# A change to a kernel

A Trainium2 kernel in raw Bass. Each change is traced through the code before it is run; then its result is given, and at the end why.

## The inputs

From the reference program:

~~~python
kernel_name = 'mk_decoder_postln_d2_seqx_r8_77da6e'
~~~

The reference program's inputs, by name, type and shape:

~~~text
x: float32 [32, 64, 512]
ctx_4096: float32 [32, 64, 512]
L0_attn_Wq: float32 [512, 512]
L0_attn_Wk: float32 [512, 128]
L0_attn_Wv: float32 [512, 128]
L0_attn_Wo: float32 [512, 512]
L0_xattn_Wq: float32 [64, 64]
L0_xattn_bq: float32 [64]
L0_xattn_Wk: float32 [64, 64]
L0_xattn_bk: float32 [64]
L0_xattn_Wv: float32 [64, 64]
L0_xattn_bv: float32 [64]
L0_xattn_Wo: float32 [64, 64]
L0_xattn_bo: float32 [64]
L0_ffn_w_gate: float32 [1376, 512]
L0_ffn_w_up: float32 [1376, 512]
L0_ffn_w_down: float32 [512, 1376]
L1_attn_Wq: float32 [4096, 512]
L1_attn_Wk_down: float32 [256, 512]
L1_attn_Wv_down: float32 [256, 512]
L1_attn_Wk_up: float32 [1024, 256]
L1_attn_Wv_up: float32 [1024, 256]
L1_attn_Wo: float32 [512, 4096]
L1_xattn_Wq: float32 [512, 64]
L1_xattn_Wk: float32 [512, 64]
L1_xattn_Wv: float32 [512, 64]
L1_xattn_Wo: float32 [64, 512]
L1_xattn_bo: float32 [64]
L1_xattn_g: float32 [1, 64, 1]
L1_ffn_gate_qweight: int32 [64, 1376]
L1_ffn_gate_scales: float16 [4, 1376]
L1_ffn_gate_zeros: int32 [4, 172]
L1_ffn_up_qweight: int32 [64, 1376]
L1_ffn_up_scales: float16 [4, 1376]
L1_ffn_up_zeros: int32 [4, 172]
L1_ffn_down_qweight: int32 [172, 512]
L1_ffn_down_scales: float16 [11, 512]
L1_ffn_down_zeros: int32 [11, 64]
~~~

## The kernel

This version passes the check below. Parts that the changes do not touch are left out, as marked.

~~~python
from contextlib import ExitStack
import numpy as np
import concourse.bass as bass
from concourse import mybir
ALU = mybir.AluOpType
ACT = mybir.ActivationFunctionType
AX = mybir.AxisListType
F32 = mybir.dt.float32
F16 = mybir.dt.float16
I32 = mybir.dt.int32
RMAX = bass.bass_isa.ReduceOp.max
P = 128
B, S, D = 32, 64, 512
ROWS = B * S
NT = ROWS // P
DC = D // P
# ... lines 17 to 19 left out
SPLIT = 64.0
SPLIT_WIDE = 8.0
def split_high(nc, out, src, factor=SPLIT):
    return nc.scalar.activation(out, src, ACT.Copy, scale=factor)
def split_low(nc, out, src, high, factor=SPLIT):
    return nc.vector.scalar_tensor_tensor(out, src, factor, high, ALU.mult, ALU.subtract)
class Scope:
# ... lines 27 to 31 left out
    def __exit__(self, *a):
        if self.sems and a[0] is None:
# ... lines 34 to 36 left out
    def sb(self, name, shape, dt=F32):
        return self.stack.enter_context(self.nc.sbuf_tensor(f"{self.name}_{name}", shape, dt))
    def ps(self, name, shape, dt=F32):
        return self.stack.enter_context(self.nc.psum_tensor(f"{self.name}_{name}", shape, dt))
    def sem(self, name):
        self.sems.append(self.nc.alloc_semaphore(f"{self.name}_{name}"))
        return self.sems[-1]
# ... lines 44 to 48 left out
class Norm:
# ... lines 50 to 77 left out
    def normed(self, dve, turn):
        dve.wait_ge(self.rstd_ready, turn)
        dve.wait_ge(self.stored, turn * 16)
        self.nc.vector.tensor_scalar(self.xn[:, :], self.y[:, :], self.mv[:, 0:1], self.rstd[:, :],
                                     ALU.subtract, ALU.mult).then_inc(self.xn_ready, 1)
# ... lines 83 to 93 left out
def attention0(nc, x_in, x_out, wq, wk, wv, wo, k):
    NH, HD, NKV = 32, 16, 8
    NQK = (NH + NKV) * HD
    with Scope(nc, "a0") as s:
# ... lines 98 to 103 left out
        NW = D + 2 * NKV * HD
        full = s.sb("full", [P, DC, NW + D])
        w_all = s.sb("w_all", [P, 2, DC, NW + D], F16)
        xt = s.sb("xt", [P, D])
        xres = s.sb("xres", [P, D])
        xT = s.sb("xT", [P, 2, DC, P], F16)
# ... lines 110 to 123 left out
        oT = s.sb("oT", [P, 2, DC, P], F16)
# ... lines 125 to 165 left out
        with s.block() as block:
            @block.sync
            def _(sp):
# ... lines 169 to 173 left out
                sp.dma_start(full[:, :, 0:n], wq.rearrange("(c p) n -> p c n", p=P)).then_inc(weights, 16)
                sp.dma_start(full[:, :, n:n + P], wk.rearrange("(c p) n -> p c n", p=P)).then_inc(weights, 16)
                sp.dma_start(full[:, :, n + P:n + 2 * P], wv.rearrange("(c p) n -> p c n", p=P)).then_inc(weights, 16)
                sp.dma_start(full[:, :, n + 2 * P:], wo.rearrange("(c p) n -> p c n", p=P)).then_inc(weights, 16)
# ... lines 178 to 306 left out
            def _(act):
                def front_x(turn):
                    act.wait_ge(xt_turned, turn)
                    split_high(nc, xT[:, 0, :, :], ps_t[:, :, :]).then_inc(x_high, 1)
# ... lines 311 to 313 left out
                def hold_values(turn, before=True):
# ... lines 315 to 317 left out
                    nc.scalar.activation(v_hold[:, :, :], ps_qkv[:, NQK:NQK + NKV * HD].rearrange("p (g d) -> p g d", d=HD),
                                         ACT.Copy, scale=SPLIT ** -2).then_inc(v_held, 1)
# ... lines 320 to 325 left out
                def exps(turn, before=True):
# ... lines 327 to 329 left out
                    nc.scalar.activation(pr[:, :, :], sc[:, :, :], ACT.Exp, scale=HD ** -0.5).then_inc(exp_ready, 1)
# ... lines 331 to 333 left out
                def keep_attended(turn):
                    act.wait_ge(o_ready, turn)
                    split_high(nc, oT[:, 0, :, :], ps_t[:, :, :]).then_inc(o_high, 1)
# ... lines 337 to 345 left out
                split_high(nc, w_all[:, 0, :, :], full[:, :, :]).then_inc(w_high, 1)
# ... lines 347 to 364 left out
            def _(dve):
                def x_low(turn):
                    dve.wait_ge(x_high, turn)
                    split_low(nc, xT[:, 1, :, :], ps_t[:, :, :], xT[:, 0, :, :]).then_inc(xT_ready, 1)
                def o_low(turn):
                    dve.wait_ge(o_high, turn)
                    split_low(nc, oT[:, 1, :, :], ps_t[:, :, :], oT[:, 0, :, :]).then_inc(oT_ready, 1)
# ... lines 372 to 401 left out
                def centre(turn):
                    dve.wait_ge(mx_ready, turn)
                    nc.vector.tensor_tensor(sc[:, :, :], sc[:, :, :], mx[:, :].unsqueeze(2).broadcast_to([P, NH, S]),
                                            ALU.subtract).then_inc(centred, 1)
# ... lines 406 to 413 left out
                def normalise(turn):
                    dve.wait_ge(xres_in, turn * 16)
                    dve.wait_ge(proj_ready, turn)
                    nc.vector.scalar_tensor_tensor(norm.y[:, :], ps_y[:, :], SPLIT ** -2, xres[:, :], ALU.mult, ALU.add
# ... lines 418 to 423 left out
                nc.vector.tensor_scalar(cos[:, :], cos[:, :], SPLIT ** -2, None, ALU.mult)
                nc.vector.tensor_scalar(sin[:, :], sin[:, :], SPLIT ** -2, None, ALU.mult).then_inc(tables, 1)
                dve.wait_ge(w_high, 1)
                split_low(nc, w_all[:, 1, :, :], full[:, :, :], w_all[:, 0, :, :]).then_inc(w_ready, 1)
# ... lines 428 to 481 left out
class Quant:
# ... lines 483 to 489 left out
        self.step = s.sem(f"{name}_step")
    def get(self, n):
        return self.par[:, n:n + 1]
    def vector(self, nc, dve):
        step, t = self.step, self.tmp
# ... lines 495 to 506 left out
        nc.vector.tensor_scalar(t[:, 2:3], t[:, 1:2], MAGIC, QMAX, ALU.subtract, ALU.min).then_inc(step, 1)
# ... lines 508 to 515 left out
def cross0(nc, x_in, ctx, x_out, w, k, xq):
# ... lines 517 to 523 left out
    with Scope(nc, "c0") as s:
# ... lines 525 to 580 left out
        with s.block() as block:
# ... lines 582 to 619 left out
            def _(pe):
# ... lines 621 to 648 left out
                def attend(turn, n, scored=None, before=True):
                    for p in range(W):
# ... lines 651 to 656 left out
                        if scored is not None:
# ... lines 658 to 684 left out
            def _(act):
# ... lines 686 to 695 left out
                def exps(turn, n):
                    act.wait_ge(centred, turn + 1)
                    act.wait_ge(wide_ready, turn * 4)
                    nc.scalar.activation(pr[:, :, :, :], dots[:, :, :, :], ACT.Exp, scale=HD ** -0.5).then_inc(exp_ready, 1)
# ... lines 700 to 721 left out
            def _(dve):
# ... lines 723 to 732 left out
                def softmax_a(turn):
# ... lines 734 to 737 left out
                    nc.vector.tensor_tensor(dots[:, :, :, :], ps_dots[:, :, :, :],
                                            mx[:, :, :].unsqueeze(2).broadcast_to([P, 4, W, BH]), ALU.subtract
# ... lines 740 to 864 left out
def ffn0(nc, x_in, x_out, w_gate, w_up, w_down, up_scratch, k, xq):
    with Scope(nc, "f0") as s:
# ... lines 867 to 869 left out
        wd = s.sb("wd", [P, 2, IT, D], F16)
        gq, uq, sq, oq = (Quant(s, s, n, NG * IT) for n in ("gate", "up", "silu", "prod"))
        with Scope(nc, "f0w") as sw:
            wgu = sw.sb("wgu", [P, 2, 2, DC, INTER], F16)
# ... lines 874 to 877 left out
def quantise_weights(nc, w_gate, w_up, w_down, k, ident, m_half, inner, wgu, wd, quants):
    BLK = 32
    with Scope(nc, "f0q") as s:
# ... lines 881 to 885 left out
        scale = s.sb("scale", [P, 2, 64])
# ... lines 887 to 891 left out
        step = s.sem("step")
# ... lines 893 to 900 left out
        with s.block() as block:
# ... lines 902 to 927 left out
            def _(dve):
                def piece(n, rows_, width, base, loaded, turn):
# ... lines 930 to 937 left out
                    nc.vector.tensor_scalar(scale[0:rows_, n, 0:nbk], big[0:rows_, 0:nbk], 1.0 / 7.0, 1e-12, ALU.mult,
                                            ALU.max).then_inc(step, 1)
                    dve.wait_ge(step, base + 2)
                    nc.vector.reciprocal(inv[0:rows_, 0:nbk], scale[0:rows_, n, 0:nbk]).then_inc(step, 1)
                    nc.vector.tensor_scalar(scale_out[0:rows_, n, 0:nbk], scale[0:rows_, n, 0:nbk], SPLIT, None, ALU.mult
# ... lines 943 to 945 left out
                def rest(n, rows_, base, turn, src, dst, flat, nbk):
# ... lines 947 to 952 left out
                    nc.vector.tensor_scalar(flat, flat, MAGIC - 8.0, MAGIC, ALU.max, ALU.subtract).then_inc(step, 1)
# ... lines 954 to 968 left out
            def _(pool):
# ... lines 970 to 975 left out
                def low(t, r0, rows_, n):
                    pool.wait_ge(high_kept, t + 1)
                    at = lambda e: wgu[:, e, :, :, bass.ds(r0, rows_)].rearrange("p m c r -> p (m c) r")
                    nc.gpsimd.tensor_tensor(at(1), whole[:, n, 0:2 * DC * P].rearrange("p (c r) -> p c r", r=P)[:, :, 0:rows_],
                                            at(0), ALU.subtract).then_inc(kept, 1)
# ... lines 981 to 983 left out
                with pool.Fori(1, GU // 2) as j:
                    for n in range(2):
                        low(2 * j + n - 2, (2 * j + n - 2) * P, P, n)
                        scaled(n, P, 2 * D, 2 * j + n + 1)
                low(GU - 3, (GU - 3) * P, P, 0)
                scaled(0, LAST, 2 * D, GU)
                low(GU - 2, (GU - 2) * P, P, 1)
                scaled(1, P, INTER, GU + 1)
                low(GU - 1, (GU - 1) * P, LAST, 0)
                for d in range(DN):
# ... lines 994 to 998 left out
                    nc.gpsimd.tensor_tensor(wd[:, 1, 0:IT - 1, cols], whole[:, t % 2, 0:(IT - 1) * P].rearrange("p (i r) -> p i r", r=P),
                                            wd[:, 0, 0:IT - 1, cols], ALU.subtract)
                    nc.gpsimd.tensor_tensor(wd[0:LAST, 1, IT - 1, cols], whole[0:LAST, t % 2, (IT - 1) * P:IT * P],
                                            wd[0:LAST, 0, IT - 1, cols], ALU.subtract).then_inc(kept, 1)
# ... lines 1003 to 1027 left out
            def _(act):
                def gate_up_piece(n, r0, rows_, turn):
                    act.wait_ge(turned, turn + 2)
                    act.wait_ge(kept, turn)
                    at = lambda b: b[:, n, 0:2 * DC * P].rearrange("p (c r) -> p c r", r=P)[:, :, 0:rows_]
                    nc.scalar.copy(at(whole), at(ps))
# ... lines 1034 to 1050 left out
def gate_up(nc, x_in, up_scratch, ident, xq, wgu, inner, gq, uq, sq):
    SIG = 65536.0
    RU, RT = 4, 3
    with Scope(nc, "f0g") as s:
# ... lines 1055 to 1057 left out
        xqT = s.sb("xqT", [P, 2, DC, ROWS], F16)
        up = s.sb("up", [P, RU, D])
        ps_t = s.ps("ps_t", [P, 2, DC, P])
        ps_w = s.ps("ps_w", [P, 4, D])
# ... lines 1062 to 1084 left out
        with s.block() as block:
# ... lines 1086 to 1101 left out
            def _(pe):
# ... lines 1103 to 1111 left out
                for m, done, kept in ((0, gate_done, gate_kept), (1, up_done, up_kept)):
                    with pe.Fori(0, NG) as g:
                        for it in range(IT):
# ... lines 1115 to 1118 left out
                            for c, a, b in products:
                                mm = pe.matmul(ps_w[0:r, bank, :], wgu[:, a, m, c, it * P:it * P + r],
# ... lines 1121 to 1124 left out
            def _(act):
                with act.Fori(0, NT // 2) as j:
                    for n in range(2):
                        turn = 2 * j + n + 1
                        act.wait_ge(x_turned, turn + 2)
                        split_high(nc, xqT[:, 0, :, bass.ds((turn - 1) * P, P)], ps_t[:, n, :, :]).then_inc(x_high, 1)
                with act.Fori(0, NG) as g:
                    for it in range(IT):
                        r = tile_rows(it)
                        act.wait_ge(gate_done, g * IT + it + 1)
                        nc.scalar.activation(inner[0:r, it, bass.ds(g * D, D)], ps_w[0:r, it % 2, :], ACT.Copy,
                                             scale=SPLIT ** -2).then_inc(gate_kept, 1)
                with act.Fori(0, NG) as g:
                    for it in range(IT):
# ... lines 1139 to 1143 left out
                        nc.scalar.activation(up[0:r, it % RU, :], ps_w[0:r, 2 + it % 2, :], ACT.Copy,
                                             scale=SPLIT ** -2).then_inc(up_kept, 1)
                        act.wait_ge(g_ready, u + 1)
                        before = max((x for x in range(IT) if x % RT == it % RT and x < it), default=None)
                        if before is None:
                            before = max(x for x in range(IT) if x % RT == it % RT) - IT
                        act.wait_ge(silu_ready, u - (it - before) + 1 + RT)
                        nc.scalar.activation(th[0:r, it % RT, :], inner[0:r, it, bass.ds(g * D, D)], ACT.Tanh,
                                             scale=0.5).then_inc(th_ready, 1)
            @block.vector
            def _(dve):
                def low(turn, n):
                    dve.wait_ge(x_high, turn)
                    at = bass.ds((turn - 1) * P, P)
                    split_low(nc, xqT[:, 1, :, at], ps_t[:, n, :, :], xqT[:, 0, :, at]).then_inc(xqT_ready, 1)
                def rounded(turn, n, j):
# ... lines 1160 to 1165 left out
                    nc.vector.tensor_scalar(xr[:, n, :], xr[:, n, :], MAGIC, xq.get(0), ALU.subtract, ALU.mult
# ... lines 1167 to 1169 left out
                with dve.Fori(0, NT // 2 - 1) as j:
                    rounded(2 * j + 2, 1, j)
                    low(2 * j + 1, 0)
                    rounded(2 * j + 3, 0, j + 1)
                    low(2 * j + 2, 1)
                rounded(NT, 1, NT // 2 - 1)
                low(NT - 1, 0)
                low(NT, 1)
# ... lines 1178 to 1188 left out
                with dve.Fori(0, NG) as g:
# ... lines 1190 to 1192 left out
                    def first(it):
# ... lines 1194 to 1200 left out
                        nc.vector.tensor_scalar(part, part, MAGIC, gq.get(0)[0:r], ALU.subtract, ALU.mult).then_inc(g_ready, 1)
# ... lines 1202 to 1215 left out
                    for it in range(IT):
                        first(it)
# ... lines 1218 to 1250 left out
def product(nc, up_scratch, inner, uq, sq, oq):
# ... lines 1252 to 1254 left out
    with Scope(nc, "f0p") as s:
        up = s.sb("up", [P, BUFS, ROWS])
        both = s.sb("both", [P, 1])
# ... lines 1258 to 1272 left out
        with s.block() as block:
# ... lines 1274 to 1288 left out
            def _(act):
                def round_gate(it, r):
                    nc.scalar.activation(gate(it, r), gate(it, r), ACT.Identity, bias=magic[0:r, 0:1], scale=sq.get(1)[0:r]
                                         ).then_inc(g_rounded, 1)
                def round_up(n, it, r, loads):
                    wait_apart(act, up_in[n], loads * 16, held)
                    nc.scalar.activation(up[0:r, n, :], up[0:r, n, :], ACT.Identity, bias=magic[0:r, 0:1],
                                         scale=uq.get(1)[0:r]).then_inc(u_rounded, 1)
                def scale_gate(it, r):
# ... lines 1298 to 1300 left out
                    nc.scalar.activation(gate(it, r), gate(it, r), ACT.Copy, scale=both[0:r, :]).then_inc(g_ready, 1)
# ... lines 1302 to 1322 left out
            def _(dve):
# ... lines 1324 to 1331 left out
                def multiply(n, it, r):
                    dve.wait_ge(g_ready, it + 1)
                    dve.wait_ge(u_clipped, it + 1)
                    nc.vector.scalar_tensor_tensor(gate(it, r), up[0:r, n, :], MAGIC, gate(it, r), ALU.subtract, ALU.mult
# ... lines 1336 to 1364 left out
def down0(nc, x_in, x_out, inner, wd, oq, m_half):
    with Scope(nc, "f0d") as s:
        xres = s.sb("xres", [P, D])
        o = s.sb("o", [P, 2, IT, P])
        op = s.sb("op", [P, 2, 2, IT, P], F16)
        scale = s.sb("scale", [P, 1])
# ... lines 1371 to 1379 left out
        with s.block() as block:
# ... lines 1381 to 1403 left out
            def _(dve):
                def round_(turn, n):
# ... lines 1406 to 1411 left out
                    nc.vector.tensor_scalar(o[:, n, :, :], o[:, n, :, :], MAGIC, scale[:, :], ALU.subtract, ALU.mult
                                            ).then_inc(o_rounded, 1)
                def finish(turn, n):
                    dve.wait_ge(xres_in, turn * 16)
                    dve.wait_ge(y_done, turn + 2)
                    nc.vector.scalar_tensor_tensor(norm.y[:, :], ps_y[:, n, :], 1.0 / (SPLIT * SPLIT_WIDE), xres[:, :],
                                                   ALU.mult, ALU.add).then_inc(norm.y_ready, 1)
                    norm.vector(dve, turn)
                nc.vector.tensor_scalar(scale[:, :], oq.get(0), SPLIT_WIDE, None, ALU.mult).then_inc(scale_ready, 1)
# ... lines 1421 to 1444 left out
            def _(pool):
                def low(turn, n):
                    pool.wait_ge(o_high, turn)
                    nc.gpsimd.tensor_tensor(op[:, n, 1, :, :], o[:, n, :, :], op[:, n, 0, :, :], ALU.subtract).then_inc(o_ready, 1)
                low(1, 0)
                low(2, 1)
                with pool.Fori(0, NT // 2 - 1) as j:
                    norm.root(pool, 2 * j + 1, m_half)
                    low(2 * j + 3, 0)
                    norm.root(pool, 2 * j + 2, m_half)
                    low(2 * j + 4, 1)
                norm.root(pool, NT - 1, m_half)
                norm.root(pool, NT, m_half)
NH1, NKV1, HD1, LAT = 32, 8, 128, 32
STEP = 256
NS = ROWS // STEP
def latent1(nc, x_in, x_out, w, lat_scratch, k):
    with Scope(nc, "a1") as s:
        ident = s.sb("ident", [P, P])
        wq = s.sb("wq", [P, 2, DC, NH1 * HD1], F16)
        wo = s.sb("wo", [P, 2, NH1, D], F16)
        wku = s.sb("wku", [P, 2, NKV1 * HD1])
        wvu = s.sb("wvu", [P, 2, NKV1 * HD1])
        latents(nc, x_in, w, lat_scratch, k, ident, (wq, wo, wku, wvu))
        attend1(nc, x_in, x_out, lat_scratch, k, ident, (wq, wo, wku, wvu))
def latents(nc, x_in, w, lat_scratch, k, ident, weights):
    PIECE = 2048
    with Scope(nc, "l1") as s:
# ... lines 1473 to 1510 left out
        with s.block() as block:
# ... lines 1512 to 1558 left out
            def _(act):
                def split(m):
                    act.wait_ge(piece_in[m % 2], 16 * (m // 2 + 1))
                    split_high(nc, pieces[m][1][0], stage[:, m % 2, :]).then_inc(high_ready, 1)
# ... lines 1563 to 1578 left out
                    ins.then_inc(moved_act, 1)
                    for m in range(per_group * g + 2, per_group * (g + 1)):
                        split(m)
            @block.vector
            def _(dve):
                def split(m):
                    dve.wait_ge(high_ready, m + 1)
                    split_low(nc, pieces[m][1][1], stage[:, m % 2, :], pieces[m][1][0]).then_inc(low_ready, 1)
                for g in range(NG):
                    split(per_group * g)
                    split(per_group * g + 1)
                    if g >= 2:
                        dve.wait_ge(stored[g % 2], 16 * (g // 2))
                    for t in (1, 3):
                        dve.wait_ge(c_done, 4 * g + t + 1)
                        ins = move(nc.vector.tensor_copy, t, g % 2)
                    ins.then_inc(moved_dve, 1)
                    for m in range(per_group * g + 2, per_group * (g + 1)):
                        split(m)
                dve.wait_ge(low_ready, len(pieces))
def attend1(nc, x_in, x_out, lat_scratch, k, ident, weights):
    G, R = NKV1, NH1 // NKV1
    BB = STEP // S
    USES = 2 + 4 + 3 * G
    with Scope(nc, "m1") as s:
        causal = s.sb("causal", [P, S])
        m_half = s.sb("m_half", [P, 1])
        xt = s.sb("xt", [P, 2, D])
        xres = s.sb("xres", [P, 2, D])
        xT = s.sb("xT", [P, 2, DC, STEP], F16)
# ... lines 1609 to 1616 stand in the diff
        ident16 = s.sb("ident16", [P, P], F16)
        mx = s.sb("mx", [P, 2 * BB])
        sm = s.sb("sm", [P, 2 * BB])
        rs = s.sb("rs", [P, 2 * BB])
        pT = s.sb("pT", [P, 2, 2, 2, P], F16)
        aT = s.sb("aT", [P, 2, R, BB, S], F16)
        norm = Norm(nc, s, ahead=2)
        ps_w = s.ps("ps_w", [P, 2, D])
        ps_s = s.ps("ps_s", [P, 2, BB, S])
        ps_p = s.ps("ps_p", [P, 2, 2, 2, P], F16)
        ps_o = s.ps("ps_o", [P, 2, BB // 2, R * S])
        ps_y = s.ps("ps_y", [P, 2, D])
        consts = s.sem("consts")
        xt_in = s.sem("xt_in")
        xres_in = s.sem("xres_in")
        lat_in = s.sem("lat_in")
        w_done = s.sem("w_done")
        w_kept = s.sem("w_kept")
        scores_ready = s.sem("scores_ready")
        masked = s.sem("masked")
        mx_ready = s.sem("mx_ready")
        centred = s.sem("centred")
        exp_ready = s.sem("exp_ready")
        sum_ready = s.sem("sum_ready")
        inv_ready = s.sem("inv_ready")
        ident16_ready = s.sem("ident16_ready")
# ... lines 1643 to 1651 stand in the diff
        x_high = s.sem("x_high")
        a_high = s.sem("a_high")
        aT_ready = s.sem("aT_ready")
        used = s.sem("used")
        wq, wo, wku, wvu = weights
        def first_use(g):
            return 2 if g == 0 else 9 + 3 * (g - 1)
        with s.block() as block:
            @block.sync
            def _(sp):
                sp.dma_start(causal[:, :], k["causal"]).then_inc(consts, 16)
                sp.dma_start(m_half[:, :], k["m_half"]).then_inc(consts, 16)
                def pair(dram, i):
                    return dram[bass.ds(i * STEP, STEP), :].rearrange("(t p) n -> p t n", p=P)
                sp.dma_start(xt[:, :, :], pair(x_in, 0)).then_inc(xt_in, 16)
                sp.dma_start(lat[:, :, :], lat_scratch[:, :, 0:STEP]).then_inc(lat_in, 16)
                sp.dma_start(xres[:, :, :], pair(x_in, 0)).then_inc(xres_in, 16)
                def stores(i):
                    for t in range(2):
                        norm.store(sp, x_out, 2 * i + t, 2 * i + t + 1)
                def load_xt(i):
                    sp.wait_ge(w_done, (i - 1) * USES + 2)
                    sp.dma_start(xt[:, :, :], pair(x_in, i)).then_inc(xt_in, 16)
                def load_lat(i):
                    sp.wait_ge(w_done, i * USES)
                    sp.dma_start(lat[:, :, :], lat_scratch[:, :, bass.ds(i * STEP, STEP)]).then_inc(lat_in, 16)
                load_xt(1)
                with sp.Fori(0, NS - 2) as i:
                    load_lat(i + 1)
                    load_xt(i + 2)
                    stores(i)
                    sp.dma_start(xres[:, :, :], pair(x_in, i + 1)).then_inc(xres_in, 16)
                load_lat(NS - 1)
                stores(NS - 2)
                sp.dma_start(xres[:, :, :], pair(x_in, NS - 1)).then_inc(xres_in, 16)
                stores(NS - 1)
                sp.wait_ge(norm.stored, 16 * (NT + 1))
            @block.tensor
            def _(pe):
                def bank(i, n):
                    pe.wait_ge(w_kept, i * USES + n + 1)
                    return ps_w[:, n % 2, :]
# ... lines 1694 to 1708 left out
                def queries(i, g, rp):
                    if g == 0 and rp == 0:
                        pe.wait_ge(w_kept, i * USES + 4)
                    b = bank(i, first_use(g) + rp)
                    for r in range(2):
                        h = R * g + 2 * rp + r
                        products = [(c, *parts) for c in range(DC) for parts in PARTS]
                        for c, m, n in products:
                            mm = pe.matmul(b[:, r * STEP:(r + 1) * STEP], wq[:, m, c, h * HD1:(h + 1) * HD1],
                                           xT[:, n, c, :], start=(c, m, n) == products[0], stop=(c, m, n) == products[-1])
                    mm.then_inc(w_done, 1)
                def keys(i, g):
                    if g == 0:
                        pe.wait_ge(lat_in, 16 * i + 16)
                    b = bank(i, first_use(g) + 2)
                    for f in range(2):
                        mm = pe.matmul(b[:, 0:STEP], wku[:, f, g * HD1:(g + 1) * HD1], lat[:, f, :],
                                       start=f == 0, stop=f == 1)
                    mm.then_inc(w_done, 1)
                def scores(i, g):
                    pe.wait_ge(w_kept, i * USES + first_use(g) + 3 + 2)
                    for bb in range(BB):
                        for rp in range(2):
                            mm = pe.matmul(ps_s[:, rp, bb, :],
                                           qT[:, g % 2, bb, 2 * rp:2 * rp + 2, :].rearrange("p r q -> p (r q)"),
                                           kT[:, g % 2, bb * S:(bb + 1) * S], start=True, stop=True)
                    mm.then_inc(scores_ready, 1)
                def turn_probs(unit):
                    pe.wait_ge(probs_split, unit)
                    for e in range(2):
                        for t in range(2):
                            for rp in range(2):
                                mm = pe.transpose(ps_p[:, e, t, rp, :], pr_parts[:, e, BB * rp + 2 * t:BB * rp + 2 * t + 2, :]
                                                  .rearrange("p b k -> p (b k)"), ident16[:, :])
# ... lines 1743 to 1754 stand in the diff
                def output(i, g, unit):
                    pe.wait_ge(aT_ready, 2 * unit)
                    if g == 0:
                        pe.wait_ge(norm.y_ready, 2 * i + 2)
                    for t in range(2):
                        products = [(r, *parts) for r in range(R) for parts in PARTS]
                        for r, m, n in products:
                            mm = pe.matmul(ps_y[:, t, :], aT[:, m, r, 2 * t:2 * t + 2, :].rearrange("p b q -> p (b q)"),
                                           wo[:, n, R * g + r, :], start=g == 0 and (r, m, n) == products[0],
                                           stop=g == G - 1 and (r, m, n) == products[-1])
                    mm.then_inc(used, 1)
                def step(i, more=True):
                    for g in range(G):
                        unit = i * G + g + 1
                        if g < G - 1:
                            queries(i, g + 1, 0)
                        elif more:
                            turn_x(i + 1)
                        if g > 0:
                            output(i, g - 1, unit - 1)
                        turn_probs(unit)
                        if g < G - 1:
                            queries(i, g + 1, 1)
                            keys(i, g + 1)
                        elif more:
                            queries(i + 1, 0, 0)
                            queries(i + 1, 0, 1)
                            keys(i + 1, 0)
                        attend(i, g, unit)
                        if g < G - 1:
                            scores(i, g + 1)
                        elif more:
                            scores(i + 1, 0)
                            values(i + 1)
                    output(i, G - 1, unit)
                pe.wait_ge(ident16_ready, 1)
                turn_x(0)
                queries(0, 0, 0)
                queries(0, 0, 1)
                keys(0, 0)
                scores(0, 0)
                values(0)
                with pe.Fori(0, NS - 1) as i:
                    step(i)
                step(NS - 1, more=False)
            @block.scalar
            def _(act):
                def keep(i, n, dst, src, scale=1.0):
                    act.wait_ge(w_done, i * USES + n + 1)
                    nc.scalar.activation(dst, src(ps_w[:, n % 2, :]), ACT.Copy, scale=scale).then_inc(w_kept, 1)
                def keep_x(i):
                    for t in range(2):
                        act.wait_ge(w_done, i * USES + t + 1)
                        split_high(nc, xT[:, 0, :, t * P:(t + 1) * P], ps_w[:, t, :].rearrange("p (c r) -> p c r", c=DC)
                                   ).then_inc(x_high, 1)
# ... lines 1810 to 1819 stand in the diff
                def keep_keys(i, g):
                    keep(i, first_use(g) + 2, kT[:, g % 2, :], lambda b: b[:, 0:STEP])
                def exps(unit):
                    act.wait_ge(centred, unit)
                    nc.scalar.activation(pr[:, :, :], sc[:, :, :], ACT.Exp, scale=HD1 ** -0.5).then_inc(exp_ready, 1)
                def step(i, more=True):
                    for g in range(G):
                        unit = i * G + g + 1
                        if g > 0:
                            exps(unit)
                        if g < G - 1:
                            keep_queries(i, g + 1, 0)
                        elif more:
                            keep_x(i + 1)
                        act.wait_ge(probs_ready, unit)
                        nc.scalar.copy(pr_parts[:, 0, :, :], pr[:, :, :]).then_inc(probs_high, 1)
                        act.wait_ge(turned, unit)
                        nc.scalar.copy(pT[:, :, :, :, :].rearrange("p e t r q -> p (e t r q)"),
                                       ps_p[:, :, :, :, :].rearrange("p e t r q -> p (e t r q)")).then_inc(pT_ready, 1)
                        if g < G - 1:
                            keep_queries(i, g + 1, 1)
                            keep_keys(i, g + 1)
                        elif more:
                            keep_queries(i + 1, 0, 0)
                            keep_queries(i + 1, 0, 1)
                            keep_keys(i + 1, 0)
                        act.wait_ge(o_done, unit)
                        act.wait_ge(used, unit)
                        for e in range(2):
                            split_high(nc, aT[:, 0, :, e::2, :].rearrange("p r t q -> p t r q"),
                                       ps_o[:, e, :, :].rearrange("p t (r q) -> p t r q", r=R), 1 / SPLIT).then_inc(a_high, 1)
                    if more:
                        keep_values(i + 1, 0)
                        exps(unit + 1)
                        keep_values(i + 1, 1)
                act.sem_inc(w_kept, 2)
                keep_x(0)
                keep_queries(0, 0, 0)
                keep_queries(0, 0, 1)
                keep_keys(0, 0)
                keep_values(0, 0)
                exps(1)
                keep_values(0, 1)
                with act.Fori(0, NS - 1) as i:
                    step(i)
                step(NS - 1, more=False)
            @block.vector
            def _(dve):
                nc.vector.tensor_copy(ident16[:, :], ident[:, :]).then_inc(ident16_ready, 1)
                dve.sem_inc(norm.stored, 16)
                dve.sem_inc(norm.y_ready, 2)
# ... lines 1871 to 1877 stand in the diff
                    dve.wait_ge(masked, unit)
                    nc.vector.tensor_reduce(mx[:, :], sc[:, :, :], AX.X, ALU.max).then_inc(mx_ready, 1)
# ... lines 1880 to 1885 stand in the diff
                    nc.vector.reciprocal(rs[:, :], sm[:, :]).then_inc(inv_ready, 1)
# ... lines 1887 to 1892 stand in the diff
                        split_low(nc, xT[:, 1, :, t * P:(t + 1) * P], ps_w[:, t, :].rearrange("p (c r) -> p c r", c=DC),
                                  xT[:, 0, :, t * P:(t + 1) * P]).then_inc(w_kept, 1)
                def attended_low(unit):
                    for e in range(2):
                        dve.wait_ge(a_high, 2 * unit - 1 + e)
                        for t in range(BB // 2):
                            ins = split_low(nc, aT[:, 1, :, 2 * t + e, :], ps_o[:, e, t, :].rearrange("p (r q) -> p r q", r=R),
                                            aT[:, 0, :, 2 * t + e, :], 1 / SPLIT)
                        ins.then_inc(aT_ready, 1)
                def finish(i):
                    dve.wait_ge(xres_in, 16 * i + 16)
                    dve.wait_ge(used, i * G + G + 1)
                    for t in range(2):
                        nc.vector.scalar_tensor_tensor(norm.y[:, :], ps_y[:, t, :], SPLIT ** -2, xres[:, t, :], ALU.mult, ALU.add
# ... lines 1907 to 1919 stand in the diff
                    softmax((NS - 1) * G + g + 1)
                attended_low(NS * G)
                finish(NS - 1)
                norm.end(dve)
            @block.gpsimd
            def _(pool):
                def probs_low(unit):
# ... lines 1927 to 1956 stand in the diff
    NP2 = 4
    NB = D // P
    with Scope(nc, "c1") as s:
        ident = s.sb("ident", [P, P])
        m_half = s.sb("m_half", [P, 1])
        seqs = s.sb("seqs", [P, 2])
        w2 = s.sb("w2", [P, 2, D])
        wv = s.sb("wv", [P, NP2, S])
        wo = s.sb("wo", [P, NP2, S])
        wvo = s.sb("wvo", [S, 8, S])
        bo_g = s.sb("bo_g", [P, 2])
        xt = s.sb("xt", [P, D])
        ct = s.sb("ct", [P, D])
        ctT = s.sb("ctT", [P, NB, P])
        xres = s.sb("xres", [P, D])
        qd = s.sb("qd", [P, NB, D])
        qs = s.sb("qs", [P, 2, NB, D])
        qmx = s.sb("qmx", [P, NB, 8])
        qsm = s.sb("qsm", [P, NB, 8])
        qrs = s.sb("qrs", [P, NB, 8])
        kmx = s.sb("kmx", [P, NP2])
        ksm = s.sb("ksm", [P, NP2])
        krs = s.sb("krs", [P, NP2])
        ek = s.sb("ek", [P, NP2, D])
        ekT = s.sb("ekT", [P, NB, D])
        sums = s.sb("sums", [S, D])
        m = s.sb("m", [P, NP2, S])
        qT = s.sb("qT", [P, NP2, D])
        fo = s.sb("fo", [P, D])
# ... lines 1986 to 1992 left out
        ps_w = s.ps("ps_w", [P, 4, D])
# ... lines 1994 to 2035 left out
        with s.block() as block:
# ... lines 2037 to 2065 left out
            def _(pe):
                def queries(seq, b, n):
                    at = slice(64 * b, 64 * b + 64)
                    pe.wait_ge(ek_ready, 4 * seq + n + 1)
                    pe.matmul(ps_w[:, n, :], xt[at, n * P:(n + 1) * P], w2[at, 0, :], start=True, stop=True
                              ).then_inc(q_done, 1)
                def keys(seq, b, n):
                    at = slice(64 * b, 64 * b + 64)
                    pe.wait_ge(q_centred, 4 * seq + n + 1)
                    pe.matmul(ps_w[:, n, :], w2[at, 1, n * P:(n + 1) * P], ct[at, :], start=True, stop=True
# ... lines 2076 to 2148 left out
                for h in range(8):
                    at = slice(S * (h % 2), S * (h % 2) + S)
                    mm = pe.matmul((ps_a, ps_f)[h % 2][0:S, h // 2 * S:h // 2 * S + S], wv[at, h // 2, :], wo[at, h // 2, :],
# ... lines 2152 to 2177 left out
            def _(act):
# ... lines 2179 to 2181 left out
                def exp_keys(seq, n):
                    act.wait_ge(kmx_ready, 4 * seq + n + 1)
                    nc.scalar.activation(ek[:, n, :], ps_w[:, n, :], ACT.Exp, bias=kmx[:, n:n + 1],
# ... lines 2185 to 2237 left out
            def _(dve):
                def centre_queries(seq, n):
                    dve.wait_ge(q_done, 4 * seq + n + 1)
                    src = ps_w[:, n, :].rearrange("p (h d) -> p h d", h=8)
                    nc.vector.tensor_reduce(qmx[:, n, :], src, AX.X, ALU.max).then_inc(qmx_ready, 1)
                    dve.wait_ge(qmx_ready, 4 * seq + n + 1)
                    nc.vector.tensor_tensor(qd[:, n, :].rearrange("p (h d) -> p h d", h=8), src,
                                            qmx[:, n, :].unsqueeze(2).broadcast_to([P, 8, S]), ALU.subtract
                                            ).then_inc(q_centred, 1)
                def key_max(seq, n):
                    dve.wait_ge(k_done, 4 * seq + n + 1)
                    nc.vector.tensor_reduce(kmx[:, n:n + 1], ps_w[:, n, :], AX.X, ALU.max, negate=True).then_inc(kmx_ready, 1)
# ... lines 2250 to 2346 left out
def ffn1(nc, x_in, out, w, k):
    with Scope(nc, "f1") as s:
        ident = s.sb("ident", [P, P])
        m_half = s.sb("m_half", [P, 1])
        wg = s.sb("wg", [P, 2, DC, INTER], F16)
        wu = s.sb("wu", [P, 2, DC, INTER], F16)
        wd = s.sb("wd", [P, 2, IT, D], F16)
        unpack(nc, w, k, ident, m_half, (wg, wu, wd))
        swiglu(nc, x_in, out, ident, m_half, wg, wu, wd)
def unpack(nc, w, k, ident, m_half, weights):
    with Scope(nc, "f1u") as s:
# ... lines 2358 to 2361 left out
        scale = s.sb("scale", [P, 2, IT * D], F16)
        full = s.sb("full", [P, 2, IT * D])
# ... lines 2364 to 2373 left out
        with s.block() as block:
            @block.sync
            def _(sp):
# ... lines 2377 to 2379 left out
                for i, (name, kt, n) in enumerate(mats):
# ... lines 2381 to 2391 left out
                    sp.dma_start(scale[:, b, 0:kt * n], ss).then_inc(w_in[b], 16)
# ... lines 2393 to 2400 left out
            def _(dve):
                dve.wait_ge(consts, 48)
                count = [0, 0]
                for i, (name, kt, n) in enumerate(mats):
# ... lines 2405 to 2408 left out
                    for r, lo, hi in parts:
                        qp = q[0:r, b, lo:hi]
                        last = nc.vector.tensor_scalar(qp, qp, nibble[0:r, :], 15, ALU.logical_shift_right, ALU.bitwise_and)
                    last.then_inc(q_ready, 1)
                    zv = z[:, 0:kt * n].rearrange("p (m j) -> p m j", j=8)
                    for j in range(8):
                        last = nc.vector.tensor_scalar(zv[:, :, j], zeros[:, b, 0:kt * n // 8], 4 * j, 15,
                                                       ALU.logical_shift_right, ALU.bitwise_and)
                    last.then_inc(z_ready, 1)
# ... lines 2418 to 2421 left out
                    for r, lo, hi in parts:
                        out = full[0:r, b, lo:hi]
                        last = nc.vector.scalar_tensor_tensor(out, q[0:r, b, lo:hi], 1.0, z[0:r, lo:hi], ALU.subtract,
                                                              ALU.subtract)
                    last.then_inc(diff, 1)
                    dve.wait_ge(diff, i + 1)
                    for r, lo, hi in parts:
                        out = full[0:r, b, lo:hi]
                        last = nc.vector.scalar_tensor_tensor(out, out, SPLIT, scale[0:r, b, lo:hi], ALU.mult, ALU.mult)
                    last.then_inc(done, 1)
                dve.wait_ge(high_ready, 3)
                for i, r, lo, hi in list(pieces())[2:]:
                    ins = nc.vector.tensor_tensor(part(i, 1, r, lo, hi), full[0:r, i % 2, lo:hi], part(i, 0, r, lo, hi),
                                                  ALU.subtract)
# ... lines 2436 to 2438 left out
            def _(act):
                for i, r, lo, hi in pieces():
                    act.wait_ge(done, i + 1)
                    ins = nc.scalar.copy(part(i, 0, r, lo, hi), full[0:r, i % 2, lo:hi])
# ... lines 2443 to 2445 left out
            def _(pool):
                for i, r, lo, hi in list(pieces())[:2]:
                    pool.wait_ge(high_ready, i + 1)
                    nc.gpsimd.tensor_tensor(part(i, 1, r, lo, hi), full[0:r, i % 2, lo:hi], part(i, 0, r, lo, hi),
                                            ALU.subtract).then_inc(low_ready, 1)
def swiglu(nc, x_in, out, ident, m_half, wg, wu, wd):
    with Scope(nc, "f1m") as s:
        xt = s.sb("xt", [P, 4, D])
        xres = s.sb("xres", [P, 4, D])
        xT = s.sb("xT", [P, 2, DC, D], F16)
# ... lines 2456 to 2458 left out
        h = s.sb("h", [P, 2, IT, D], F16)
        y16 = s.sb("y16", [P, 2, D], F16)
# ... lines 2461 to 2479 left out
        with s.block() as block:
# ... lines 2481 to 2530 left out
            def _(act):
                act.sem_inc(y_kept, 2)
                with act.Fori(0, NG) as g:
                    for t in range(4):
                        act.wait_ge(x_turned, 4 * g + t + 1)
                        split_high(nc, xT[:, 0, :, t * P:(t + 1) * P], ps_t[:, t % 2, :, :]).then_inc(x_high, 1)
                    def h_part(it):
# ... lines 2538 to 2541 left out
                        split_high(nc, h[0:r, 0, it, :], hf[0:r, it % 2, :], SPLIT_WIDE).then_inc(h_high, 1)
                    for it in range(IT):
                        r = tile_rows(it)
                        act.wait_ge(g_done, g * IT + it + 1)
                        nc.scalar.activation(th[0:r, it % 2, :], ps_g[0:r, it % 2, :], ACT.Tanh, scale=0.5 / SPLIT ** 2
# ... lines 2547 to 2550 left out
                    for t in range(4):
                        act.wait_ge(y_done, 4 * g + t + 2)
                        act.wait_ge(norm.y_ready, 4 * g + t + 1)
                        nc.scalar.activation(y16[:, t % 2, :], ps_y[:, t % 2, :], ACT.Copy, scale=1.0 / (SPLIT * SPLIT_WIDE)
                                             ).then_inc(y_kept, 1)
            @block.vector
            def _(dve):
# ... lines 2558 to 2563 left out
                with dve.Fori(0, NG) as g:
                    for t in range(4):
                        dve.wait_ge(x_high, 4 * g + t + 1)
                        split_low(nc, xT[:, 1, :, t * P:(t + 1) * P], ps_t[:, t % 2, :, :], xT[:, 0, :, t * P:(t + 1) * P]
                                  ).then_inc(xT_ready, 1)
                    def h_part(it):
                        r = tile_rows(it)
                        dve.wait_ge(h_high, g * IT + it + 1)
                        split_low(nc, h[0:r, 1, it, :], hf[0:r, it % 2, :], h[0:r, 0, it, :], SPLIT_WIDE).then_inc(h_ready, 1)
                    for it in range(IT):
# ... lines 2574 to 2580 left out
                        nc.vector.scalar_tensor_tensor(hf[0:r, it % 2, :], t1[0:r, it % 2, :], 0.5 / SPLIT ** 4,
# ... lines 2582 to 2617 left out
def constants():
# ... lines 2619 to 2623 left out
    return {
# ... lines 2625 to 2629 left out
        "m_half": np.full((P, 1), -0.5, np.float32),
        "m_half8": np.full((P, 8), -0.5, np.float32),
# ... lines 2632 to 2665 left out
    both = lambda a: np.concatenate([a, a], 0)
# ... lines 2667 to 2679 left out
~~~

## The check

Each version is built for the chip and then run in the instruction-level simulator with its race detector on. The run must end, and the outputs must be finite and agree with the reference within bounds. A version can fail by a data race, a semaphore race, a deadlock, NaN or inf, wrong values, a read of memory that it has not written, or a refusal by the build. The simulator fills memory that was never written with NaN and refuses most reads of bytes that still belong to an earlier tile.

## Change 1, to the kernel above

~~~diff
--- before.py
+++ after.py
@@ -1609,8 +1609,7 @@
         lat = s.sb("lat", [P, 4, STEP])
         qT = s.sb("qT", [P, 2, BB, R, S])
         kT = s.sb("kT", [P, 2, STEP])
-        v = s.sb("v", [P, 2, G * HD1])
-        v_parts = s.sb("v_parts", [P, 2, 2, G * HD1], F16)
+        v = s.sb("v", [P, 2, 2, G * HD1], F16)
         sc = s.sb("sc", [P, 2 * BB, S])
         pr = s.sb("pr", [P, 2 * BB, S])
         pr_parts = s.sb("pr_parts", [P, 2, 2 * BB, S], F16)
@@ -1643,9 +1642,7 @@
         probs_ready = s.sem("probs_ready")
         probs_high = s.sem("probs_high")
         probs_split = s.sem("probs_split")
-        v_kept = s.sem("v_kept")
         v_high = s.sem("v_high")
-        v_split = s.sem("v_split")
         turned = s.sem("turned")
         pT_ready = s.sem("pT_ready")
         o_done = s.sem("o_done")
@@ -1743,12 +1740,12 @@
                     mm.then_inc(turned, 1)
                 def attend(i, g, unit):
                     if g == 0:
-                        pe.wait_ge(v_split, 4 * i + 4)
+                        pe.wait_ge(w_kept, i * USES + 9 + 2)
                     pe.wait_ge(pT_ready, unit)
                     for bb in range(BB):
                         at = slice(64 * (bb % 2), 64 * (bb % 2) + 64)
                         for m, n in PARTS:
-                            mm = pe.matmul(ps_o[:, bb % 2, bb // 2, :], v_parts[at, m, bb // 2, g * HD1:(g + 1) * HD1],
+                            mm = pe.matmul(ps_o[:, bb % 2, bb // 2, :], v[at, m, bb // 2, g * HD1:(g + 1) * HD1],
                                            pT[at, n, bb // 2, :, :].rearrange("p r q -> p (r q)"),
                                            start=(m, n) == PARTS[0], stop=(m, n) == PARTS[-1])
                     mm.then_inc(o_done, 1)
@@ -1810,10 +1807,7 @@
                 def keep_values(i, t):
                     for h in range(2):
                         act.wait_ge(w_done, i * USES + 5 + 2 * t + h + 1)
-                        nc.scalar.activation(v[:, t, h * D:(h + 1) * D], ps_w[:, (5 + 2 * t + h) % 2, :], ACT.Copy, scale=SPLIT
-                                             ).then_inc(v_kept, 1)
-                        act.wait_ge(v_kept, 4 * i + 2 * t + h + 1)
-                        act.sem_inc(w_kept, 1)
+                        split_high(nc, v[:, 0, t, h * D:(h + 1) * D], ps_w[:, (5 + 2 * t + h) % 2, :]).then_inc(v_high, 1)
                 def keep_queries(i, g, rp):
                     keep(i, first_use(g) + rp, qT[:, g % 2, :, 2 * rp:2 * rp + 2, :].rearrange("p b r q -> p r b q"),
                          lambda b: b.rearrange("p (r b q) -> p r b q", r=2, q=S), scale=SPLIT ** -2)
@@ -1871,7 +1865,12 @@
                 dve.sem_inc(used, 1)
                 dve.wait_ge(consts, 32)
                 n = 2 * BB
-                def softmax(unit):
+                def values_low(i, t):
+                    for h in range(2):
+                        dve.wait_ge(v_high, 4 * i + 2 * t + h + 1)
+                        split_low(nc, v[:, 1, t, h * D:(h + 1) * D], ps_w[:, (5 + 2 * t + h) % 2, :],
+                                  v[:, 0, t, h * D:(h + 1) * D]).then_inc(w_kept, 1)
+                def softmax(unit, i=None):
                     dve.wait_ge(scores_ready, unit)
                     nc.vector.tensor_tensor(sc[:, :, :], ps_s[:, :, :, :].rearrange("p r b k -> p (r b) k"),
                                             causal[:, :].unsqueeze(1).broadcast_to([P, n, S]), ALU.add).then_inc(masked, 1)
@@ -1880,6 +1879,8 @@
                     dve.wait_ge(mx_ready, unit)
                     nc.vector.tensor_tensor(sc[:, :, :], sc[:, :, :], mx[:, :].unsqueeze(2).broadcast_to([P, n, S]),
                                             ALU.subtract).then_inc(centred, 1)
+                    if i is not None:
+                        values_low(i, 0)
                     dve.wait_ge(exp_ready, unit)
                     nc.vector.tensor_reduce(sm[:, :], pr[:, :, :], AX.X, ALU.add).then_inc(sum_ready, 1)
                     dve.wait_ge(sum_ready, unit)
@@ -1887,6 +1888,8 @@
                     dve.wait_ge(inv_ready, unit)
                     nc.vector.scalar_tensor_tensor(pr[:, :, :], pr[:, :, :], SPLIT, rs[:, :].unsqueeze(2).broadcast_to([P, n, S]),
                                                    ALU.mult, ALU.mult).then_inc(probs_ready, 1)
+                    if i is not None:
+                        values_low(i, 1)
                 def x_low(i):
                     for t in range(2):
                         dve.wait_ge(x_high, 2 * i + t + 1)
@@ -1907,13 +1910,13 @@
                                                        ).then_inc(norm.y_ready, 1)
                         norm.vector(dve, 2 * i + t + 1)
                 x_low(0)
-                softmax(1)
+                softmax(1, 0)
                 with dve.Fori(0, NS - 1) as i:
                     for g in range(G):
                         if g == G - 1:
                             x_low(i + 1)
                         attended_low(i * G + g + 1)
-                        softmax(i * G + g + 2)
+                        softmax(i * G + g + 2, i + 1 if g == G - 1 else None)
                     finish(i)
                 for g in range(1, G):
                     attended_low((NS - 1) * G + g)
@@ -1927,30 +1930,18 @@
                     pool.wait_ge(probs_high, unit)
                     nc.gpsimd.tensor_tensor(pr_parts[:, 1, :, :], pr[:, :, :], pr_parts[:, 0, :, :], ALU.subtract
                                             ).then_inc(probs_split, 1)
-                def split_values(i):
-                    for n in range(4):
-                        t, h = n // 2, n % 2
-                        full = v[:, t, h * D:(h + 1) * D]
-                        high, low = (v_parts[:, e, t, h * D:(h + 1) * D] for e in range(2))
-                        pool.wait_ge(v_kept, 4 * i + n + 1)
-                        nc.gpsimd.tensor_copy(high, full).then_inc(v_high, 1)
-                        pool.wait_ge(v_high, 4 * i + n + 1)
-                        nc.gpsimd.tensor_tensor(low, full, high, ALU.subtract).then_inc(v_split, 1)
-                def step(i, first=False, last=False):
+                def step(i, first=False):
                     probs_low(i * G + 1)
                     if not first:
                         for t in range(2):
                             norm.root(pool, 2 * i + t - 1, m_half)
                     for g in range(1, G):
                         probs_low(i * G + g + 1)
-                    if not last:
-                        split_values(i + 1)
                 pool.wait_ge(consts, 32)
-                split_values(0)
                 step(0, first=True)
                 with pool.Fori(1, NS - 1) as i:
                     step(i)
-                step(NS - 1, last=True)
+                step(NS - 1)
                 for t in range(2):
                     norm.root(pool, 2 * NS + t - 1, m_half)
 def cross1(nc, x_in, ctx, x_out, w, k):
~~~

### Trace

**Step 1, the diff in order.**
- Buffers: the fp32 `v` and the F16 `v_parts` become one F16 `v` of `[P, 2, 2, G * HD1]`. SBUF shrinks by 8192 bytes per partition.
- Semaphores: `v_kept` and `v_split` go, `v_high` stays.
- PE `attend`: the wait becomes `w_kept >= i * USES + 9 + 2`, and the stationary operand is read from `v[at, m, ...]`.
- ACT `keep_values`: one `split_high` from `ps_w` into `v[:, 0, ...]` that increments `v_high`. The `act.sem_inc(w_kept, 1)` is gone.
- DVE: new `values_low(i, t)` reads `ps_w` and increments `w_kept`. `softmax` takes `i` and calls it twice.
- DVE calls: `softmax(1, 0)`, and `i + 1` is passed at `g == G - 1`.
- Pool: `split_values` and the `last` flag are removed.

**Step 2, values and operands.** Before, `v` held 64 times the bank, its high part was the F16 rounding and its low part the remainder. Now `split_high` writes F16 of 64·src, and `split_low` computes src·64 − high into F16. These are the same numbers. `split_low` has one PSUM input (`ps_w`) and one SBUF input (`v[:, 0]`), so it stays inside the limit of one PSUM tensor input per VectorE instruction. Output and `v` input are SBUF F16 at partition 0. The indices are `[part, t, h*D]` on the write and `[m, bb // 2, g*HD1]` on the read, which agree in axis order. Shapes are `[P, 512]` on all sides. Legal.

**Step 3, numbering of w_kept.** `USES` is 2 + 4 + 24 = 30. In round i, uses 0 and 1 are the turned x, 2 and 3 the first queries, 4 the keys and 5 to 8 the values. Uses 9 and 10 are the queries of g = 1, and 11 its keys. ACT starts with `act.sem_inc(w_kept, 2)`. `bank(i, n)` waits for `i*30 + n + 1`, so its meaning is "uses 0 to n−2 are kept". That meaning holds only if the increments arrive in order of use. Now uses 5 to 8 are counted by DVE, their neighbours 4 and 9 by ACT.

**Step 4, the handover from ACT to DVE (use 4 to use 5).** Could DVE count use 5 before ACT counts use 4? `values_low(0, 0)` waits `v_high >= 1`, incremented by an ACT instruction behind `keep_keys(0, 0)`. ScalarE's queue is strict FIFO, and each activation's increment comes at its completion. DVE's count of use 5 thus follows. Closed by `dve.wait_ge(v_high, 4 * i + 2 * t + h + 1)`.

**Step 5, is there a deadlock?** First trip: PE runs `scores(0, 0)` and then `values(0)`. Bank 7 needs `w_kept >= 8`, which is use 5 by DVE. DVE reaches it after `centred`, which needs only scores and the mask. ACT has meanwhile run `keep_values(0, 0)` and waits in `exps(1)` for `centred`, issued before `values_low(0, 0)`. Use 8 needs 9, which is use 6, again from `values_low(0, 0)`. `keep_values(0, 1)` then supplies `v_high` 3 and 4 for `values_low(0, 1)`. A middle trip, g = 7: PE does `attend`, `scores(i + 1, 0)`, `values(i + 1)`, `output`. DVE does `x_low`, `attended_low`, `softmax`, `finish`. ACT gives `a_high` before `keep_values(i + 1, 0)`. Nothing waits backwards. In the last round no `i` is passed, and PE and ACT do no values either. No cycle. The body of PE's `values` is left out, but it is unchanged and makes uses 5 to 8.

**Step 6, reuse of v.** Round i + 1 overwrites `v[:, 0]` while `attend(i, 7)` could still be reading it. ACT has passed `act.wait_ge(o_done, unit)` for g = 7 before `keep_values(i + 1, 0)`. DVE's write of `v[:, 1]` follows through `v_high`. Ordered.

**Step 7, the handover from DVE back to ACT (use 8 to use 9).** Can ACT count use 9 before DVE counts use 8? Round 0 by hand. After uses 0 to 7, `w_kept` = 2 + 8 = 10. PE starts `queries(0, 1, 0)`, whose `bank(0, 9)` waits for 10. That is met by the first half of `values_low(0, 1)`. PE then increments `w_done` to 10. ACT, past its `split_high` of use 8, runs `keep_queries(0, 1, 0)`: it waits `w_done >= 10` and increments `w_kept`. DVE's second half, which reads use 8 from bank 0, waits only for `v_high >= 4` and follows use 7 on DVE. Neither increment waits for the other.

PE's next wait on `w_kept` is `bank(0, 10)`, `w_kept >= 11`. It can be met by 10 + use 9 from ACT, without use 8 from DVE. Before the change both came from ACT in order.

**Step 8, does another edge close it?** Between uses 9 and 10 PE runs `turn_probs(1)`, waiting on `probs_split`. That comes from Pool, behind `probs_high` from ACT, behind `probs_ready` from DVE. But `probs_ready` is incremented before `values_low(i, 1)` in `softmax`, so the chain does not cover use 8. `attended_low(1)` comes after `attend`, too late. In later rounds `output(i, G - 1, unit)` stands between use 8 and the next round's use 9, but waits on `aT_ready` of work before the softmax. No edge.

The same handover at uses 1 and 2 carries its own wait: `if g == 0 and rp == 0: pe.wait_ge(w_kept, i * USES + 4)`, which holds use 2 until both `x_low` counts are in. At use 9 no such wait exists.

**Step 9, what follows from it.** With the wait for 11 met by ACT, PE writes use 10 into bank 0 (10 % 2) while DVE may still read use 8 there. That would also be an unordered access and a PSUM bank collision. The wait in `attend`, `i * USES + 9 + 2` = 11, is weak likewise: uses 0 to 7 plus 9 reach it, so the low part of t = 1, h = 1 is unproven. By time alone DVE would win, because use 9 is 24 matmuls against one 512-element VectorE instruction. Values would likely come out right, but the race remains for a detector that follows ordering.

**Step 10, Pool.** `split_values` leaves with its waits. `probs_low` and `norm.root` keep their order, and `step(NS - 1)` matches the new signature. No printed line still names `v_kept`, `v_split` or `v_parts`.

**Step 11, weighing.** Space, operands, values and progress hold. The fault is `w_kept >= i*30 + 11` on PE, which ACT's increment can meet without DVE's, the two being unordered. The data race on bank 0 is its consequence and ranks second. The forecast is a semaphore race, first at round 0, use 10.

Verdict before the run: it fails with a semaphore race (chance of passing: 9 in 100).

### Result

The version failed with a data race.

~~~text
PsumBankConflict: PSUM bank conflict (core 0): PE WRITE(m1_ps_w) and the earlier DVE READ(m1_ps_w) both use PSUM bank 0, partitions 0-31, and nothing orders them: the earlier instruction is DVE instruction #2418 and engine PE is only synchronized with DVE instructions through #2417.
Prior Instruction I-10232 : DVE TensorScalarPtr wait:S[m1_v_high]>=4 out=[dt.float16@m1_v_set+3584:[[4096, 128], [1, 512]]] in=[dt.float32@m1_ps_w_set:[[1024, 128], [1, 512]], 64, dt.float16@m1_v_set+1536:[[4096, 128], [1, 512]]] op0=AluOpType.mult reverse0=False op1=AluOpType.subtract reverse1=False apply_transpose=False is_tensor_scalar_addr=False is_scalar_tensor_tensor=True is_tensor_tensor_scan=False negate_second_output=False  update:S[m1_w_kept]++1
Current Instruction I-8048 :  PE Matmult wait:S[m1_w_kept]>=R[PE_tmp_8045] out=[dt.float32@m1_ps_w_set:[[1024, 128], [1, 256]]] in=[dt.float16@m1_xT_set:[[2048, 128], [1, 256]], dt.float16@a1_wq_set+768:[[32768, 128], [1, 128]]] start_tensor_calc=True stop_tensor_calc=False tile_size=(128, 128) tile_position=(0, 0) 
~~~

## Trying a fix

Steps 7 to 9 found it. PE I-8048 starts use 10 in bank 0; DVE I-10232, its `m1_v_high` wait at 4, still reads use 8 there. PE knows DVE through #2417, not #2418. The repair must count use 8 before use 9 is issued.

~~~diff
--- before.py
+++ after.py
@@ -1707,4 +1707,6 @@
                     if g == 0 and rp == 0:
                         pe.wait_ge(w_kept, i * USES + 4)
+                    if g == 1 and rp == 0:
+                        pe.wait_ge(w_kept, i * USES + 9 + 2)
                     b = bank(i, first_use(g) + rp)
                     for r in range(2):
~~~

Before use 9 is issued, only uses 0 to 8 and the initial 2 can make 11, so the wait proves DVE's last read and orders ACT's next count behind it. It also makes the wait in `attend` sound. The new risk is deadlock, but `values_low(i, 1)` needs only matmuls, exponentials and `a_high` issued earlier. No space or count changes; a second hidden fault is the remaining doubt. Chance of passing: 91 in 100.

The patched version passed the check.

The run confirms the added PE wait for this check; nothing was run on a chip. It cures the fault but orders more than needed: use 9 goes to bank 1, yet now waits for use 8's read of bank 0, giving up that overlap. "needs only matmuls, exponentials and `a_high`" is false: `values_low` also waits on `v_high`, from `keep_values`, and in later rounds it stands behind DVE's earlier waits, such as those in `finish`. The deadlock argument survives: `keep_values(i, 1)` reads matmuls that PE issues before the new wait, and the patched run ended. That the repair "must count use 8 before use 9 is issued" is too strict: a wait on ACT for the count of use 8, ahead of its count of use 9, would also keep the counts in order. Nor does the message show that DVE "still reads" use 8; it says that nothing orders that earlier read before the write. The other handovers, from use 1 to 2, 4 to 5 and 29 to the next round's use 0, have waits.

## Why change 1 failed

A count guards a bank only if reaching it implies that bank's last read. In the message PE's wait on `m1_w_kept` does not imply DVE's read of bank 0; before the change ACT made both counts in use order, so the same count implied the last read of use 8. The Trainium skill's page "PSUM — Partial Sum Buffer" says that an overlapping PE write and DVE read on one bank × quadrant raises an error and mostly spoils the read. Whether they would overlap on a chip is unclear.

The trace in hindsight. Steps 7 and 9 found the pair, the wait and the bank. Step 11 rightly called the bank conflict a consequence of the weak wait, but ranked it second and forecast a semaphore race. When use 9's count meets the wait, use 8's count is ordered after neither the wait nor that count, but use 9's count already reaches PE through `probs_split` before the wait. The run does not show whether the detector would have reported this too. It reported the unordered bank accesses, which the result names a data race, so that pair deserved first rank.

Step 9's "24 matmuls" also rests on three entries in `PARTS`, whose length is not printed. Its guess that DVE would win in time agrees with the message's "earlier DVE READ". In the patched version the count of `i * USES + 11` is completed only by DVE's count of use 8.

To carry over. When one engine's share of a counting semaphore moves to another engine, check each handover between the two for a wait, or a chain of waits, that orders the later count after the earlier one or after the wait that needs the earlier one. Where there is none and the count that guards a buffer can be reached without the earlier one, the accesses to that buffer are unordered unless another edge orders them; here the check reported that access.
